# A change to a kernel

A Trainium2 kernel in raw Bass. Each change is traced through the code before it is run; then its result is given, and at the end why.

## The inputs

From the reference program:

~~~python
kernel_name = 'mk_prb_d1_jaxref_r8_855086'
_drawn_inputs = setup_inputs
def setup_inputs(seed: int=0):
    np.random.seed(seed)
    _w = jnp.asarray
    def _L0_attn_setup():
        import jax, jax.numpy as jnp
        import numpy as np
        DIM = 128
        NUM_HEADS = 16
        key = jax.random.key(seed)
        k_x, k_qw, k_qb, k_pw, k_pb = jax.random.split(key, 5)
        x = jax.random.normal(k_x, (2, 256, DIM), dtype=jnp.float32)
        s = 1.0 / np.sqrt(DIM)
        qkv_w = jax.random.uniform(k_qw, (3 * DIM, DIM), minval=-s, maxval=s, dtype=jnp.float32)
        qkv_b = jax.random.uniform(k_qb, (3 * DIM,), minval=-s, maxval=s, dtype=jnp.float32)
        proj_w = jax.random.uniform(k_pw, (DIM, DIM), minval=-s, maxval=s, dtype=jnp.float32)
        proj_b = jax.random.uniform(k_pb, (DIM,), minval=-s, maxval=s, dtype=jnp.float32)
        return {'x': x, 'qkv_w': qkv_w, 'qkv_b': qkv_b, 'proj_w': proj_w, 'proj_b': proj_b}
    _L0_attn_in = _L0_attn_setup()
    def _L0_ffn_setup():
        import jax, jax.numpy as jnp
        import numpy as np
        B, T, D, H, E, TOPK = (2, 256, 128, 512, 8, 2)
        def sq_relu(x):
            return jnp.square(jax.nn.relu(x))
        key = jax.random.key(seed)
        ks = jax.random.split(key, 6)
        s = 0.02
        return {'x': jax.random.normal(ks[0], (B, T, D), dtype=jnp.float32), 'W_router': jax.random.normal(ks[1], (D, E), dtype=jnp.float32) * s, 'W_up': jax.random.normal(ks[2], (E, D, H), dtype=jnp.float32) * s, 'W_down': jax.random.normal(ks[3], (E, H, D), dtype=jnp.float32) * s, 'W_sh_up': jax.random.normal(ks[4], (D, H), dtype=jnp.float32) * s, 'W_sh_down': jax.random.normal(ks[5], (H, D), dtype=jnp.float32) * s}
    _L0_ffn_in = _L0_ffn_setup()
    _d = {'L0_attn_x': _L0_attn_in['x'], 'L0_attn_qkv_w': _L0_attn_in['qkv_w'], 'L0_attn_qkv_b': _L0_attn_in['qkv_b'], 'L0_attn_proj_w': _L0_attn_in['proj_w'], 'L0_attn_proj_b': _L0_attn_in['proj_b'], 'L0_ffn_W_router': _L0_ffn_in['W_router'], 'L0_ffn_W_up': _L0_ffn_in['W_up'], 'L0_ffn_W_down': _L0_ffn_in['W_down'], 'L0_ffn_W_sh_up': _L0_ffn_in['W_sh_up'], 'L0_ffn_W_sh_down': _L0_ffn_in['W_sh_down']}
    _x0 = _d['L0_attn_x']
    _d['L0_attn_x'] = jax.random.normal(jax.random.fold_in(jax.random.key(seed), 1), (16, 256, 128), dtype=_x0.dtype)
    del _x0
    return _d
def setup_inputs(seed=0):
    import zlib
    import numpy as np
    out = dict(_drawn_inputs(seed))
    spreads = {}
    factors = {'L0_ffn_W_router': 3.229, 'L0_ffn_W_up': 3.105, 'L0_ffn_W_down': 2.84}
    for name, (base, spread) in spreads.items():
        noise = np.random.default_rng([zlib.crc32(name.encode()), seed]).standard_normal(out[name].shape)
        drawn = base * np.exp(spread * noise) if base else spread * noise
        out[name] = jnp.asarray(drawn.astype(out[name].dtype))
    for name, factor in factors.items():
        out[name] = (out[name] * factor).astype(out[name].dtype)
    return out
~~~

## The kernel

This version passes the check below. Parts that the changes do not touch are left out, as marked.

~~~python
from contextlib import ExitStack
import concourse.bass as bass
from concourse import mybir
F32 = mybir.dt.float32
F32R = mybir.dt.float32r
I32 = mybir.dt.int32
ALU = mybir.AluOpType
ACT = mybir.ActivationFunctionType
AX_X = mybir.AxisListType.X
P = 128
B, T, D = 16, 256, 128
NH, HD = 16, 8
QUADS, LANES = 4, 4
TT = T // P
TILES = B * TT
E, H = 8, 512
# ... lines 17 to 20 left out
SLOTS = 8
VW = 32
ONE = 2 * HD
CHUNK = 4
CHUNKS = TILES // CHUNK
POOLED = 3
PARTS = 3
TOP = 31
BANDS = 3
# ... lines 30 to 57 stand in the diff
        up_lo = sb("up_lo", [P, H], F32R)
        block_w = sb("block_w", [P, 4, H])
        block_hi = sb("block_hi", [P, 2, H], F32R)
        block_lo = sb("block_lo", [P, 2, H], F32R)
        block_relu = sb("block_relu", [P, 2, 2 * T])
# ... lines 63 to 69 left out
        ident = sb("ident", [P, P])
        bias = sb("bias", [P, 2])
        bias_rows = sb("bias_rows", [P, 2 * D])
        stats = sb("stats", [P, TILES, 6])
        mean_var = sb("mean_var", [P, TILES, 2])
        norms = sb("norms", [P, 4, TILES])
        chosen_rows = sb("chosen_rows", [P, 4, TILES])
        rank = sb("rank", [P, E])
        tile_counts = sb("tile_counts", [P, 6, E])
        tile_starts = sb("tile_starts", [P, TILES])
        block_index = sb("block_index", [1, PAIRS])
        block_expert = sb("block_expert", [1, PAIRS])
# ... lines 82 to 87 stand in the diff
        resid = sb("resid", [P, 2, TT * D])
        early = sb("early", [P, EARLY, TT * D])
        later = sb("later", [P, 2, TILES * E])
        same = sb("same", [P, E])
        part_hi = sb("part_hi", [P, 2, 2, T], F32R)
# ... lines 93 to 102 left out
        attn_T = sb("attn_T", [P, T])
        relu_T = sb("relu_T", [P, 2 * T])
        hidden_T = sb("hidden_T", [P, HC, T])
        rows = probs[0:1].rearrange("p a b -> p (a b)")
# ... lines 107 to 114 stand in the diff
        tile_sums = gathered[:, 0, 2:4, :]
        counts = down_w[:, LATE:].rearrange("p e c d -> p (e c d)")[:, 6 * TILES * E:7 * TILES * E + E]
        def table(k):
            w = TILES * E
            return down_w[:, LATE:].rearrange("p e c d -> p (e c d)")[:, k * w:k * w + w].rearrange("p (t e) -> p t e", e=E)
        sbank = bank("sbank", 2)
# ... lines 121 to 124 left out
        fbank = bank("fbank")
        s_half = [sbank[:, 512 * k:512 * k + 512] for k in range(2)]
        t_half = [tbank[:, 512 * k:512 * k + 512] for k in range(2)]
        tokens_loaded = [sem(f"tokens_loaded{c}") for c in range(5)]
# ... lines 129 to 157 left out
        dve_link = sem("dve_link")
# ... lines 159 to 165 left out
        counts_kept = sem("counts_kept")
        chosen_ready = sem("chosen_ready")
# ... lines 168 to 174 stand in the diff
        pair_lo_ready = sem("pair_lo_ready")
        block_up_done = sem("block_up_done")
        block_relu_ready = sem("block_relu_ready")
        block_squared = sem("block_squared")
        pair_down_done = sem("pair_down_done")
        result_ready = sem("result_ready")
# ... lines 181 to 186 stand in the diff
        qk_projected = sem("qk_projected")
        qk_hi_ready = sem("qk_hi_ready")
# ... lines 189 to 198 left out
        batch_added = sem("batch_added")
# ... lines 200 to 215 left out
        stored = sem("stored")
        def wait(eng, s, n):
            if n > 0:
                eng.wait_ge(s, n)
# ... lines 220 to 228 left out
        def steps(step, eng):
            for p in (-1, 0, 1, 2):
                step(p, 0, p)
            rounds = (PAIRS - 4) // 4
            with eng.Fori(0, rounds) as i:
                for c in range(3, 7):
                    step(i * 4 + c, i, c)
            for p in range(3 + 4 * rounds, PAIRS + 1):
                step(p, 0, p)
        def has(p):
            return not isinstance(p, int) or 0 <= p < PAIRS
        block = ctx.enter_context(nc.Block())
        @block.sync
        def _(sp):
# ... lines 243 to 249 stand in the diff
                sp.dma_start(dst, src).then_inc(weights_loaded[k], 16)
            tokens(1, 4, 12)
            tokens(2, 12, 20)
            sp.dma_start(rawsh, w_sup).then_inc(shared_up_loaded, 16)
            tokens(3, 20, 26)
            tokens(4, 26, 32)
            sp.dma_start(down_w[:, 0], w_sdown.rearrange("(c p) d -> p c d", p=P)).then_inc(shared_down_loaded, 16)
            rows_of = wprojT.rearrange("(n g q d) c -> n q g d c", n=2, g=2, q=LANES)
            for n in range(2):
                for q in range(LANES):
                    for g in range(2):
                        to = 64 * n + 16 * q + HD * g
                        sp.dma_start(wproj[to:to + HD], rows_of[n, q, g]).then_inc(weights_loaded[4], 16)
            sp.wait_ge(bands_set, 2)
            def residual(b):
                sp.dma_start(resid[:, b % 2, :].rearrange("p (t d) -> p t d", t=TT),
                             xv[:, b * TT:b * TT + TT, :]).then_inc(resid_loaded[b % 2], 16)
            def place(c, dst, src, part):
                sp.dma_start(dst[part::4, c % BANDS, :, :].bitcast(F32), src.bitcast(F32)).then_inc(bands_placed[c % 2], 16)
            def bands(c):
                r = c % 2
                sp.wait_ge(qk_hi_ready, c + 1)
                if c == 1:
                    sp.wait_ge(slots_zeroed, 32)
                wait(sp, scores_T_done, (c - BANDS + 1) * SLOTS)
# ... lines 275 to 278 left out
                sp.wait_ge(qk_lo_ready, c + 1)
                place(c, q_bands, part_lo[:, r, 0, :], 1)
                place(c, k_bands, part_lo[:, r, 1, :], 2)
            def maxima(c, n):
                sp.wait_ge(max_rows_ready, 2 * c + n + 1)
# ... lines 284 to 294 stand in the diff
                    maxima(b + 1, 0)
                    if b != ROUTED_AT:
# ... lines 297 to 302 stand in the diff
            up_rows = w_up.rearrange("e p h -> (e p) h")
            def load_w(q, slot):
                sp.reg_load(row, block_up[0:1, bass.ds(q, 1)])
# ... lines 306 to 327 stand in the diff
                residual(ROUTED_AT + 1)
                for q in range(2):
                    load_next(q, q)
                rounds = (PAIRS - 8) // 4
# ... lines 332 to 343 stand in the diff
                    if b == 4:
                        sp.wait_ge(places_ready, 2)
                    for e in {1: range(2), 2: range(2, 4), 4: range(4, 6), 5: range(6, 8)}[b]:
                        sp.dma_start(down_w[:, e + 1], w_down[e].rearrange("(c p) d -> p c d", p=P)).then_inc(down_loaded, 16)
                if b == 6:
                    for q in range(4):
# ... lines 350 to 356 stand in the diff
        def _(pool):
            nc.gpsimd.memset(ident[:], 0.0).then_inc(ident_ready, 1)
            pool.wait_ge(ident_ready, 1)
            nc.gpsimd.affine_select(out=ident[:], in_=ident[:], compare_op=ALU.not_equal, fill=1.0, base=0,
                                    pattern=[[-1, P]], channel_multiplier=1).then_inc(ident_ready, 1)
# ... lines 362 to 365 left out
            def selectors():
                nc.gpsimd.memset(sel, 1.0).then_inc(selectors_ready, 1)
                pool.wait_ge(selectors_ready, 1)
                nc.gpsimd.affine_select(out=sel[:, 0, :], in_=sel[:, 0, :], compare_op=ALU.is_gt, fill=0.0, base=0,
# ... lines 370 to 375 stand in the diff
                pool.wait_ge(resid_loaded[b % 2], 16 * (b // 2 + 1))
                x2 = resid[:, b % 2, :].rearrange("p (t d) -> p t d", t=TT)
                nc.gpsimd.tensor_tensor(x2, x2, bias_rows[:, D:].unsqueeze(1).to_broadcast([P, TT, D]),
                                        ALU.add).then_inc(resid_biased, 1)
# ... lines 380 to 400 stand in the diff
                nc.gpsimd.tensor_tensor(up_lo[:], src, up_hi[:].bitcast(F32), ALU.subtract).then_inc(up_lo_ready, 1)
            selectors()
            pool.wait_ge(shared_up_loaded, 16)
            split(rawsh)
# ... lines 405 to 411 stand in the diff
            for h in range(2):
                nc.gpsimd.tensor_copy(later[:, h, 0:TILES * E].rearrange("p (t e) -> p t e", e=E),
                                      same[:].unsqueeze(1).to_broadcast([P, TILES, E])).then_inc(later_ready, 1)
                pool.wait_ge(later_ready, 2 * h + 1)
                nc.gpsimd.affine_select(out=later[:, h, 0:TILES * E], in_=later[:, h, 0:TILES * E], compare_op=ALU.is_gt, fill=0.0,
                                        base=-P * h, pattern=[[1, TILES * E]], channel_multiplier=-1).then_inc(later_ready, 1)
            links = [0]
            def link(ins):
                links[0] += 1
                ins.then_inc(pool_link, 1)
                pool.wait_ge(pool_link, links[0])
            def place():
                spot, work, halves, spots = table(0), table(3), table(4), chosen_rows[:, 2, :].unsqueeze(2)
                pool.wait_ge(expert_starts_ready, 1)
                link(nc.gpsimd.tensor_tensor(spot, table(6), tile_counts[:, 4, :].unsqueeze(1).to_broadcast([P, TILES, E]), ALU.add))
                for k in range(2):
                    link(nc.gpsimd.tensor_tensor(work, spot, table(1 + k), ALU.mult))
                    link(nc.gpsimd.tensor_tensor(halves[:, :, 0:4], work[:, :, 0:4], work[:, :, 4:8], ALU.add))
                    link(nc.gpsimd.tensor_tensor(halves[:, :, 4:6], halves[:, :, 0:2], halves[:, :, 2:4], ALU.add))
                    link(nc.gpsimd.tensor_tensor(spots, halves[:, :, 4:5], halves[:, :, 5:6], ALU.add))
# ... lines 432 to 463 stand in the diff
                act.wait_ge(chunk_turned, c + 1)
                nc.scalar.activation(xT_hi[:, 512 * c:512 * c + 512], t_half[c % 2], ACT.Copy).then_inc(xT_hi_ready, 1)
            def roots(k, t0, t1):
                act.wait_ge(variances_ready, k)
# ... lines 468 to 474 stand in the diff
                if c == 1:
                    roots(2, CHUNK, 3 * CHUNK)
# ... lines 477 to 488 left out
            nc.scalar.activation(bias[:], wbank[:, 0:2], ACT.Copy)
            nc.scalar.activation(bias_rows[:], wbank[:, 128:384], ACT.Copy).then_inc(bias_ready, 1)
            act.wait_ge(bias_ready, 1)
# ... lines 492 to 500 stand in the diff
            def routing(b, j):
                if (b, j) == (0, 2):
                    act.wait_ge(logits_ready, CHUNKS)
                    nc.scalar.activation(table(0).rearrange("p t e -> p (t e)"), fbank[:, 0:TILES * E], ACT.Exp,
                                         scale=-1.0).then_inc(exp_logits_ready, 1)
                    act.wait_ge(exp_logits_ready, 1)
                    nc.scalar.activation(table(0), table(0), ACT.Identity, bias=1.0).then_inc(exp_logits_ready, 1)
                if (b, j) == (1, 0):
                    act.wait_ge(tile_sums_done, 1)
                    nc.scalar.activation(tile_sums.rearrange("p h d -> p (h d)"), fbank[:, 0:2 * P], ACT.Copy).then_inc(tile_sums_kept, 1)
                if (b, j) == (1, 1):
                    act.wait_ge(counted, 1)
                    nc.scalar.activation(counts, fbank[:, 0:TILES * E + E], ACT.Copy).then_inc(counts_kept, 1)
            def high_qk(c):
                act.wait_ge(qk_projected, c + 1)
                wait(act, bands_placed[c % 2], 96 * (c // 2))
                for qk in range(2):
                    ins = nc.scalar.activation(part_hi[:, c % 2, qk, :], pbank[:, qk * T:qk * T + T], ACT.Identity,
                                               bias=bias[:, qk:qk + 1])
                ins.then_inc(qk_hi_ready, 1)
            def keep_output(c, n):
                act.wait_ge(values_done, c * QUADS + 2 * n + 2)
# ... lines 523 to 579 left out
            def wait_any(s, n):
                if not isinstance(n, int) or n > 0:
                    act.wait_ge(s, n)
            def step(p, i, c):
                if has(p + 1):
                    act.wait_ge(block_w_loaded[(c + 1) % 4], i * 16 + ((c + 1) // 4 + 1) * 16)
                    wait_any(block_up_done, p * 2)
                    nc.scalar.activation(block_hi[:, (c + 1) % 2, :], block_w[:, (c + 1) % 4, :], ACT.Copy).then_inc(block_hi_ready, 1)
                if has(p):
                    for k in range(2):
                        act.wait_ge(block_up_done, p * 2 + (k + 1))
                        wait_any(block_squared, p * 2 + (k - 1))
                        nc.scalar.activation(block_relu[:, k, :], (t_half, (wbank[:], fbank[:]))[c % 2][k], ACT.Relu).then_inc(block_relu_ready, 1)
                if has(p + 1):
                    act.wait_ge(pair_turned, p + 2)
                    nc.scalar.activation(pair_hi[:].rearrange("p k d -> p (k d)"), s_half[0][:, 0:2 * P],
                                         ACT.Copy).then_inc(pair_hi_ready, 1)
# ... lines 597 to 603 stand in the diff
                body(b)
                after(b)
                if b == ROUTED_AT:
                    steps(step, act)
        @block.vector
        def _(dve):
            chain = [0]
            def link(ins):
                chain[0] += 1
                ins.then_inc(dve_link, 1)
# ... lines 614 to 620 stand in the diff
                    nc.vector.bn_aggr(mean_var[:, t, :], stats[:, t, :]).then_inc(dve_link, 1)
                chain[0] += t1 - t0
                dve.wait_ge(dve_link, chain[0])
                nc.vector.tensor_scalar(norms[:, 0, t0:t1], mean_var[:, t0:t1, 1], EPS, None, ALU.add).then_inc(variances_ready, 1)
            def inverse_roots(k, t0, t1):
# ... lines 626 to 630 left out
                link(nc.vector.tensor_scalar(w, w, -0.5, 1.5, ALU.mult, ALU.add))
                link(nc.vector.tensor_tensor(y, w, z, ALU.mult))
                nc.vector.scalar_tensor_tensor(out=z, in0=mean_var[:, t0:t1, 0], scalar=-1.0, in1=y, op0=ALU.mult,
                                               op1=ALU.mult).then_inc(rstd_ready, 1)
# ... lines 635 to 641 stand in the diff
                dve.wait_ge(xT_hi_ready, c + 1)
                cols = slice(512 * c, 512 * c + 512)
                nc.vector.tensor_tensor(xT_lo[:, cols], t_half[c % 2], xT_hi[:, cols].bitcast(F32),
                                        ALU.subtract).then_inc(xT_lo_ready, 1)
            def same_experts():
                dve.wait_ge(ident_ready, 2)
                nc.vector.tensor_reduce(same[:], ident[:].rearrange("p (k e) -> p e k", e=E), AX_X, ALU.add).then_inc(same_ready, 1)
            def prepare(c):
                if c == 1:
                    inverse_roots(2, CHUNK, 3 * CHUNK)
                    for k in range(2, 5):
                        dve.wait_ge(tokens_loaded[k], 16)
# ... lines 654 to 660 left out
            dve.wait_ge(tokens_loaded[0], 16)
# ... lines 662 to 672 left out
            for qk in range(2):
# ... lines 674 to 676 left out
                ins = nc.vector.tensor_tensor(l, w, h.bitcast(F32), ALU.subtract)
# ... lines 678 to 680 left out
            link(nc.vector.tensor_copy(wv_hi, wst[:, 2 * D:]))
            nc.vector.tensor_tensor(wv_lo, wst[:, 2 * D:], wv_hi.bitcast(F32), ALU.subtract)
            link(nc.vector.tensor_copy(w_hi[:, 0:E], wrouter[:]))
# ... lines 684 to 690 stand in the diff
            def choose(j):
                p, work, rest = table(0), table(3), table(4)
                wt = rank[:].unsqueeze(1).to_broadcast([P, TILES, E])
# ... lines 694 to 727 left out
            def place(j):
# ... lines 729 to 736 left out
                if j == 1:
                    for c in range(3):
                        step = 1 << c
# ... lines 740 to 752 left out
            def low_qk(c):
                dve.wait_ge(qk_hi_ready, c + 1)
                dve.wait_ge(bias_ready, 1)
                for qk in range(2):
                    ins = nc.vector.scalar_tensor_tensor(
# ... lines 758 to 776 left out
            def keep_values(c):
                dve.wait_ge(v_projected, c + 1)
                nc.vector.tensor_tensor(
# ... lines 780 to 782 left out
                    ALU.add).then_inc(v_ready, 1)
            def normalise(c, n):
                dve.wait_ge(out_turned, 2 * c + n + 1)
                wait(dve, attn_turned, c)
# ... lines 787 to 789 left out
                for t in range(TT):
                    ins = nc.vector.tensor_tensor(
                        attn[:, t, 64 * n:64 * n + 64].rearrange("p (q g d) -> p q g d", q=LANES, g=2),
                        m[:, t, :, 0:ONE].rearrange("p q (g d) -> p q g d", g=2),
                        recips[:, n, :].rearrange("p (t q g) -> p t q g", t=TT, q=LANES)[:, t].unsqueeze(3).to_broadcast([P, LANES, 2, HD]),
                        ALU.mult)
                ins.then_inc(attn_ready, 1)
            def add_batch(c):
# ... lines 798 to 824 stand in the diff
                    if (b, j) in TURN:
# ... lines 826 to 852 left out
            def wait_any(s, n):
                if not isinstance(n, int) or n > 0:
                    dve.wait_ge(s, n)
            def step(p, i, c):
                if has(p + 1):
                    dve.wait_ge(block_hi_ready, p + 2)
                    nc.vector.tensor_tensor(block_lo[:, (c + 1) % 2, :], block_w[:, (c + 1) % 4, :],
                                            block_hi[:, (c + 1) % 2, :].bitcast(F32), ALU.subtract).then_inc(block_lo_ready, 1)
                if has(p):
                    for k in range(2):
                        dve.wait_ge(block_relu_ready, p * 2 + (k + 1))
                        if k == 0:
                            wait_any(pair_down_done, p - 1)
                        nc.vector.tensor_tensor(hr[:, c % 2, 2 * k:2 * k + 2, :].rearrange("p c m -> p (c m)"), block_relu[:, k, :],
                                                block_relu[:, k, :], ALU.mult).then_inc(block_squared, 1)
                if has(p + 1):
                    dve.wait_ge(pair_hi_ready, p + 2)
                    nc.vector.tensor_tensor(pair_lo[:].rearrange("p k d -> p (k d)"), s_half[0][:, 0:2 * P],
                                            pair_hi[:].bitcast(F32).rearrange("p k d -> p (k d)"),
                                            ALU.subtract).then_inc(pair_lo_ready, 1)
            for b in ITERATIONS:
                body(b)
                if b == -1:
# ... lines 876 to 882 stand in the diff
        def _(pe):
# ... lines 884 to 887 left out
            def transposed(c):
# ... lines 889 to 892 left out
                else:
# ... lines 894 to 900 stand in the diff
                pe.wait_ge(xT_lo_ready, c + 1)
                for t in range(CHUNK * c, CHUNK * c + CHUNK):
                    cols = slice(t * P, t * P + P)
                    ins = three(fbank[:, t * E:t * E + WIDE], xT_hi[:, cols], xT_lo[:, cols], w_hi[:, 0:WIDE], w_lo[:, 0:WIDE])
# ... lines 905 to 927 left out
            def count():
                pe.wait_ge(tile_sums_kept, 1)
                pe.wait_ge(later_ready, 4)
                n = TILES * E
                nc.tensor.matmul(fbank[:, 0:n], sel[:, 0, :], chosen, start=True, stop=False)
                for h in range(2):
                    nc.tensor.matmul(fbank[:, 0:n], tile_sums[:, h, :], later[:, h, 0:n], start=False, stop=h == 1)
                for h in range(2):
                    ins = nc.tensor.matmul(fbank[:, n:n + E], tile_sums[:, h, :], same[:], start=h == 0, stop=h == 1)
                ins.then_inc(counted, 1)
# ... lines 938 to 1129 left out
            def wait_any(s, n):
                if not isinstance(n, int) or n > 0:
                    pe.wait_ge(s, n)
            experts = [pe.alloc_register(f"expert{r}") for r in range(2)]
            Dnf = down_w[:].rearrange("p e c d -> p (e c d)")
            def step(p, i, c):
                if has(p):
                    pe.wait_ge(pair_lo_ready, p + 1)
                    pe.wait_ge(block_lo_ready, p + 1)
                    wait_any(block_relu_ready, p * 2 - 2)
                    xh, xl = (a[:].rearrange("p k d -> p (k d)") for a in (pair_hi, pair_lo))
                    for m in range(HC):
                        o = (t_half, (wbank[:], fbank[:]))[c % 2][m // 2][:, m % 2 * T:m % 2 * T + T]
                        w = slice(m * P, m * P + P)
                        ins = three(o, block_hi[:, c % 2, w], block_lo[:, c % 2, w], xh, xl)
                        if m % 2:
                            ins.then_inc(block_up_done, 1)
# ... lines 1147 to 1153 stand in the diff
                    pe.wait_ge(block_squared, p * 2)
                    at = pe.snap(experts[(c - 1) % 2], min_val=H, max_val=E * H)
                    for k in range(2):
                        for m in range(HC):
                            ins = nc.tensor.matmul(pbank[:, k * D:k * D + D], hr[:, (c - 1) % 2, m, k * P:k * P + P],
                                                   Dnf[:, bass.ds(at + m * D, D)], start=m == 0, stop=m == HC - 1)
                    ins.then_inc(pair_down_done, 1)
                if has(p + 1):
                    pe.reg_load(experts[(c - 1) % 2], block_down[0:1, bass.ds(p + 1, 1)])
            def routed():
                pe.wait_ge(maxes_ready, (ROUTED_AT + 2) * SLOTS)
                pe.wait_ge(exps_ready, (ROUTED_AT + 1) * SLOTS)
                pe.wait_ge(qk_lo_ready, ROUTED_AT + 3)
                pe.wait_ge(v_ready, ROUTED_AT + 2)
                pe.wait_ge(attn_ready, 2 * ROUTED_AT + 1)
                pe.wait_ge(max_rows_ready, 2 * ROUTED_AT + 3)
                pe.wait_ge(batch_added, ROUTED_AT)
# ... lines 1171 to 1179 left out
def kernel(L0_attn_x, L0_attn_qkv_w, L0_attn_qkv_b, L0_attn_proj_w, L0_attn_proj_b, L0_ffn_W_router,
# ... lines 1181 to 1194 left out
    slots = nc.dram_tensor("slots", (NT * P, D), F32, kind="Internal").ap()
    results = nc.dram_tensor("results", (NT * P, D), F32, kind="Internal").ap()
    build(nc, *args, slots, results, out)
    return run_bass_kernel_spmd(nc, [arrays], core_ids=[0]).results[0]["out_0"]
~~~

## The check

Each version is built for the chip and then run in the instruction-level simulator with its race detector on. The run must end, and the outputs must be finite and agree with the reference within bounds. A version can fail by a data race, a semaphore race, a deadlock, NaN or inf, wrong values, a read of memory that it has not written, or a refusal by the build. The simulator fills memory that was never written with NaN and refuses most reads of bytes that still belong to an earlier tile. The race detector takes semaphore waits and drains, with what follows from them, as order. Queue order serves between TensorE's matmuls and transposes, except in the row-tile case below; on another engine it does not order a compute instruction's write after an earlier compute instruction's read, whatever the distance. It also counts as data races, when nothing orders them, two engines on one PSUM bank and 32-partition quadrant, reads included; two matmuls from different row tiles of one tiling mode into one bank and quadrant; and two Pool instructions in which different Q7 cores both read or both write the same 16 partitions, the cores being counted from each operand's start partition. A wait on an engine's compute instruction covers its earlier compute instructions. Most reads of SBUF or PSUM bytes last written under another tensor's name are refused, padding included.

## Change 1, to the kernel above

~~~diff
--- before.py
+++ after.py
@@ -30,28 +30,32 @@
 PAIRS = TILES + E - 1
 NT = 2 * PAIRS
 LATE = FFNS - 4
-ROUTED_AT = 8
+ROUTED_AT = 9
 TURN = {(-2, 3): 1, (-2, 5): 2, (-1, 0): 3, (-1, 2): 4, (-1, 4): 5, (-1, 6): 6, (-1, 7): 7}
 ROUTE = {(-2, 2): 0, (-1, 1): 1, (-1, 3): 2, (-1, 4): 3, (-1, 5): 4, (-1, 7): 5, (0, 0): 6, (0, 1): 7}
 CHOOSE = {(0, 3): (0, 1), (0, 4): (2,), (0, 5): (3,), (0, 6): (4,), (0, 7): (5,), (1, 0): (6,), (3, 0): (7,), (3, 3): (8,), (3, 5): (9,), (3, 6): (10,)}
 PLACE = {(1, 2): 0, (1, 3): 1, (2, 2): 2, (3, 2): 3, (4, 2): 4}
 FIRST = (1, 6)
-SHARE = (2, 1, 1, 1, 1, 1, 1, 1)
+W = 2 * TILES
+ROW = D + 1
 EARLY = 1
-GATHER = [(b, j) for b in range(ROUTED_AT + 1, B) for j in (0, 1, 2, 3, 3, 4, 5, 6, 7)]
-FINAL = {divmod(max(b * SLOTS + j + 3, (c + 2) * SLOTS), SLOTS): c for c, (b, j) in enumerate(GATHER[3::4])}
+ADDED = [(b, j) for b in range(ROUTED_AT + 1, ROUTED_AT + 5) for j in (1, 4, 7)] + [(B - 2, 2), (B - 1, 1)]
+ADD = {s: c for c, s in enumerate(ADDED)}
+LAST = len(ADDED)
+FINAL = {(B, 0): LAST}
 RING = 3
 WIDE = 256
 FILL = {(-2, 3): 22, (-1, 0): 16}
 def build(nc, x, wqkvT, bqkv, wprojT, bproj, w_router, w_up, w_down, w_sup, w_sdown, slots, results, out):
     with ExitStack() as ctx:
+        tagged = nc.dram_tensor("tagged", (NT * P, ROW), F32, kind="Internal").ap()
         def sb(name, shape, dt=F32):
             return ctx.enter_context(nc.sbuf_tensor(name, shape, dt))
         def bank(name, n=1):
             return ctx.enter_context(nc.psum_tensor(name, [P, 512 * n], F32))
         def sem(name):
             return ctx.enter_context(nc.semaphore(name))
-        X = sb("X", [P, TILES, D])
+        X = sb("X", [P, TILES, ROW])
         xT_hi = sb("xT_hi", [P, B * T], F32R)
         xT_lo = sb("xT_lo", [P, B * T], F32R)
         up_hi = sb("up_hi", [P, H], F32R)
@@ -82,6 +86,7 @@
         block_up = sb("block_up", [1, PAIRS], I32)
         block_down = sb("block_down", [1, PAIRS], I32)
         place_of = sb("place_of", [P, 2, TILES], I32)
+        block_tags = sb("block_tags", [P, 4, 2], I32)
         pair_hi = sb("pair_hi", [P, 2, P], F32R)
         pair_lo = sb("pair_lo", [P, 2, P], F32R)
         gathered = sb("gathered", [P, RING, 2 * TT, D])
@@ -107,8 +112,9 @@
         sel = gathered[:, 0, 0:2, :]
         rawsh = out_raw[:].rearrange("p n t -> p (n t)")
         wst = gathered[:, 1].rearrange("p a d -> p (a d)")[:, 0:3 * D]
-        xs = [a.rearrange("p (k d) -> p k d", d=D)[:, 2 * k:2 * k + 2]
-              for a in (gathered[:, 1].rearrange("p a d -> p (a d)"), relu_T[:]) for k in range(2)]
+        homes = gathered[:, 1:3].rearrange("p r a d -> p (r a d)")
+        xs = [a.rearrange("p (k d) -> p k d", d=ROW) for a in
+              (homes[:, 0:2 * ROW], homes[:, 2 * ROW:4 * ROW], homes[:, 4 * ROW:6 * ROW], relu_T[:, 0:2 * ROW])]
         hr = probs[:, 0:2].rearrange("p r (c m) -> p r c m", c=HC)
         ys = gathered[:, 0]
         last_hidden = block_w[:].rearrange("p r (c m) -> p (r c) m", m=T)[:, 0:HC]
@@ -168,7 +174,10 @@
         counted = sem("counted")
         block_expert_ready = sem("block_expert_ready")
         places_ready = sem("places_ready")
-        scattered = [sem("scattered0"), sem("scattered1")]
+        scattered = [[sem(f"scattered{r}_{t}") for t in range(TT)] for r in range(2)]
+        tags_set = sem("tags_set")
+        tags_moved = sem("tags_moved")
+        tags_kept = sem("tags_kept")
         pair_loaded = [sem(f"pair_loaded{c}") for c in range(4)]
         pair_turned = sem("pair_turned")
         pair_hi_ready = sem("pair_hi_ready")
@@ -181,6 +190,7 @@
         result_stored = [sem("result_stored0"), sem("result_stored1")]
         rows_gathered = [sem(f"rows_gathered{c}") for c in range(RING)]
         batch_final = sem("batch_final")
+        late_final = sem("late_final")
         first_expert_added = sem("first_expert_added")
         resid_loaded = [sem("resid_loaded0"), sem("resid_loaded1")]
         resid_biased = sem("resid_biased")
@@ -243,7 +253,7 @@
             xv = x.rearrange("b (t p) d -> p (b t) d", p=P)
             ov = out.rearrange("b (t p) d -> p (b t) d", p=P)
             def tokens(k, t0, t1):
-                sp.dma_start(X[:, t0:t1, :], xv[:, t0:t1, :]).then_inc(tokens_loaded[k], 16)
+                sp.dma_start(X[:, t0:t1, 0:D], xv[:, t0:t1, :]).then_inc(tokens_loaded[k], 16)
             tokens(0, 0, 4)
             for k, (dst, src) in enumerate(((wst[:], wqkvT), (rows[0:1, 0:384], bqkv), (rows[0:1, 384:512], bproj),
                                             (wrouter[:], w_router))):
@@ -284,11 +294,23 @@
                 sp.dma_start(q_bands[TOP::32, c % BANDS, 2 * n:2 * n + 2, :].bitcast(F32),
                              max_rows[:, n, :].bitcast(F32)).then_inc(maxes_placed[n], 16)
             def store(c):
-                sp.wait_ge(batch_final, c + 1)
-                sp.dma_start(ov[:, c * TT:c * TT + TT, :], X[:, c * TT:c * TT + TT, :]).then_inc(stored, 16)
+                if c < LAST:
+                    sp.wait_ge(batch_final, c + 1)
+                else:
+                    sp.wait_ge(late_final, c - LAST + 1)
+                sp.dma_start(ov[:, c * TT:c * TT + TT, :], X[:, c * TT:c * TT + TT, 0:D]).then_inc(stored, 16)
+            def gather(c):
+                wait(sp, batch_final, c - RING + 1)
+                rows_ = results[1:1 + W * P, :].rearrange("(p w) d -> p w d", w=W)
+                sp.dma_start(gathered[:, c % RING], rows_[:, c * 2 * TT:(c + 1) * 2 * TT, :]).then_inc(rows_gathered[c % RING], 16)
             def body(b):
                 if has_values(b):
                     maxima(b, 1)
+                if b == ROUTED_AT + 1:
+                    for r in range(2):
+                        sp.wait_ge(result_stored[r], 32 * ((PAIRS + 1 - r) // 2))
+                    for c in range(RING):
+                        gather(c)
                 if has_projections(b):
                     bands(b + 2)
                 if has_maxima(b):
@@ -297,6 +319,10 @@
                         wait(sp, batch_added, b)
                         residual(b + 1)
                 for j in range(SLOTS):
+                    if (b, j) in ADD:
+                        store(ADD[b, j])
+                        if ADD[b, j] + RING < B:
+                            gather(ADD[b, j] + RING)
                     if (b, j) in FINAL:
                         store(FINAL[b, j])
             row = sp.alloc_register("expert_row")
@@ -306,22 +332,20 @@
                 sp.dma_start(block_w[:, slot, :], up_rows[bass.ds(sp.snap(row, min_val=0, max_val=(E - 1) * P), P), :]
                              ).then_inc(block_w_loaded[slot], 16)
             def routed():
-                sp.wait_ge(scattered[0], 16 * TILES)
-                sp.wait_ge(scattered[1], 16 * TILES)
+                for r in range(2):
+                    for t in range(TT):
+                        sp.wait_ge(scattered[r][t], 16 * B)
                 def load(q, slot):
-                    rows_ = slots[bass.ds(q * 2 * P, 2 * P), :].rearrange("(k p) d -> p k d", p=P)
+                    rows_ = tagged[bass.ds(q * 2 * P, 2 * P), :].rearrange("(k p) d -> p k d", p=P)
                     sp.dma_start(xs[slot], rows_).then_inc(pair_loaded[slot], 16)
                 def load_next(q, slot):
                     sp.wait_ge(pair_turned, q + 1)
+                    sp.wait_ge(tags_kept, q + 1)
                     load(q + 4, slot)
                     sp.wait_ge(block_lo_ready, q + 1)
                     load_w(q + 4, slot)
-                def store_result(q, r):
-                    sp.wait_ge(result_ready, q + 1)
-                    rows_ = results[bass.ds(q * 2 * P, 2 * P), :].rearrange("(k p) d -> p k d", p=P)
-                    sp.dma_start(rows_, ys[:, 2 * r:2 * r + 2, :]).then_inc(result_stored[r], 16)
                 for q in range(4):
-                    if q == 2:
+                    if q == 3:
                         sp.wait_ge(batch_projected, ROUTED_AT)
                     load(q, q)
                 sp.wait_ge(batch_added, ROUTED_AT)
@@ -332,12 +356,8 @@
                 with sp.Fori(0, rounds) as i:
                     for c in range(2, 6):
                         load_next(i * 4 + c, c % 4)
-                        store_result(i * 4 + (c - 2), c % 2)
                 for q in range(2 + 4 * rounds, PAIRS - 4):
                     load_next(q, q % 4)
-                    store_result(q - 2, q % 2)
-                for q in range(PAIRS - 6, PAIRS):
-                    store_result(q, q % 2)
             for b in ITERATIONS:
                 body(b)
                 if b in (1, 2, 4, 5):
@@ -350,7 +370,7 @@
                         load_w(q, q)
                 if b == ROUTED_AT:
                     routed()
-            for c in range(len(FINAL), B):
+            for c in range(LAST + 1, B):
                 store(c)
             sp.wait_ge(stored, 16 * B)
         @block.gpsimd
@@ -370,6 +390,8 @@
                                         pattern=[[1, P]], channel_multiplier=-1).then_inc(selectors_ready, 1)
                 nc.gpsimd.iota(tile_starts[:], pattern=[[2 * P, TILES]], base=0, channel_multiplier=0,
                                allow_small_or_imprecise_dtypes=True).then_inc(selectors_ready, 1)
+                nc.gpsimd.iota(X[:, :, D], pattern=[[2, TILES]], base=1, channel_multiplier=W,
+                               allow_small_or_imprecise_dtypes=True).then_inc(tags_set, 1)
                 nc.gpsimd.iota(block_index[:], pattern=[[1, PAIRS]], base=0, channel_multiplier=0,
                                allow_small_or_imprecise_dtypes=True).then_inc(selectors_ready, 1)
             def add_bias(b):
@@ -380,21 +402,42 @@
             def after_scores(b, j):
                 pool.wait_ge(scores_T_done, b * SLOTS + j + 1)
             def dispatch(n):
-                t, k = n // 2, n % 2
-                r, c = t // TT % 2, t // TT // 2
-                if n % (2 * TT) == 0 and c:
-                    pool.wait_ge(scattered[r], 64 * c)
+                c, k, t = n // 4, n // 2 % 2, n % 2
+                tile, arrived = c * TT + t, scattered[c % 2][t]
+                if k == 0:
+                    wait(pool, arrived, 32 * (c // 2))
+                else:
+                    pool.wait_ge(arrived, 32 * (c // 2) + 16)
+                    nc.gpsimd.tensor_scalar(X[:, tile, D:ROW], X[:, tile, D:ROW], 1.0, None, ALU.add).then_inc(tags_moved, 1)
+                    pool.wait_ge(tags_moved, tile + 1)
                 pool.indirect_dma_start(
-                    out=slots, out_offset=bass.IndirectOffsetOnAxis(ap=place_of[:, k, t:t + 1], axis=0),
-                    in_=X[:, t, :], in_offset=None).then_inc(scattered[r], 16)
-            def collect(n):
-                c, k, t = n // 4, n // 2 % 2, n % 2
-                if n % 4 == 0 and c >= RING:
-                    pool.wait_ge(batch_final, c - RING + 1)
-                pool.indirect_dma_start(
-                    out=gathered[:, c % RING, k * TT + t, :], out_offset=None, in_=results,
-                    in_offset=bass.IndirectOffsetOnAxis(ap=place_of[:, k, c * TT + t:c * TT + t + 1], axis=0),
-                ).then_inc(rows_gathered[c % RING], 16)
+                    out=tagged, out_offset=bass.IndirectOffsetOnAxis(ap=place_of[:, k, tile:tile + 1], axis=0),
+                    in_=X[:, tile, :], in_offset=None).then_inc(arrived, 16)
+            def add_rows(c):
+                pool.wait_ge(rows_gathered[c % RING], 16 * (c // RING + 1))
+                pool.wait_ge(batch_added, max(c + 1, 5))
+                rows_ = gathered[:, c % RING].rearrange("p (t k) d -> p t k d", k=2)
+                weights = chosen_rows[:, 0:2, c * TT:c * TT + TT].rearrange("p k t -> p t k").unsqueeze(3).to_broadcast([P, TT, 2, D])
+                link(nc.gpsimd.tensor_tensor(rows_, rows_, weights, ALU.mult))
+                own = X[:, c * TT:c * TT + TT, 0:D]
+                before = early[:, c, :].rearrange("p (t d) -> p t d", t=TT) if c < EARLY else own
+                link(nc.gpsimd.tensor_tensor(own, before, rows_[:, :, 0, :], ALU.add))
+                nc.gpsimd.tensor_tensor(own, own, rows_[:, :, 1, :], ALU.add).then_inc(batch_final, 1)
+            def step(p, i, c):
+                if has(p + 1):
+                    pool.wait_ge(pair_loaded[(c + 1) % 4], i * 16 + ((c + 1) // 4 + 1) * 16)
+                    if not isinstance(p, int) or p >= 3:
+                        pool.wait_ge(result_stored[(c - 1) % 2], i * 64 + (c - 1) // 2 * 32)
+                    nc.gpsimd.tensor_copy(block_tags[:, (c + 1) % 4, :], xs[(c + 1) % 4][:, :, D]).then_inc(tags_kept, 1)
+                if has(p - 1):
+                    pool.wait_ge(result_ready, p)
+                    pool.wait_ge(tags_kept, p)
+                    for k in range(2):
+                        if k and has(p + 1):
+                            pool.wait_ge(block_up_done, p * 2 + 4)
+                        pool.indirect_dma_start(
+                            out=results, out_offset=bass.IndirectOffsetOnAxis(ap=block_tags[:, (c - 1) % 4, k:k + 1], axis=0),
+                            in_=ys[:, (c - 1) % 2 * 2 + k, :], in_offset=None).then_inc(result_stored[(c - 1) % 2], 16)
             def split(src):
                 nc.gpsimd.tensor_copy(up_hi[:], src).then_inc(up_hi_ready, 1)
                 pool.wait_ge(up_hi_ready, 1)
@@ -405,7 +448,7 @@
             pool.wait_ge(rstd_ready, 3)
             for c in range(CHUNKS - POOLED, CHUNKS):
                 for t in range(CHUNK * c, CHUNK * c + CHUNK):
-                    ins = nc.gpsimd.tensor_scalar(X[:, t, :], X[:, t, :], mean_var[:, t, 0:1], norms[:, 1, t:t + 1],
+                    ins = nc.gpsimd.tensor_scalar(X[:, t, 0:D], X[:, t, 0:D], mean_var[:, t, 0:1], norms[:, 1, t:t + 1],
                                                   ALU.subtract, ALU.mult)
                 ins.then_inc(pooled_ready, 1)
             pool.wait_ge(same_ready, 1)
@@ -432,32 +475,25 @@
                     nc.gpsimd.tensor_copy(place_of[:, k, :], chosen_rows[:, 2, :]).then_inc(places_ready, 1)
                     pool.wait_ge(places_ready, k + 1)
             pool.wait_ge(bias_ready, 1)
-            sent, fetched = 0, 0
+            pool.wait_ge(tags_set, 1)
+            sent = 0
             for b in range(B):
                 if b < 2:
                     add_bias(b)
                 if b == FIRST[0]:
                     place()
                     pool.wait_ge(slots_zeroed, 32)
-                if b == ROUTED_AT + 1:
-                    for r in range(2):
-                        pool.wait_ge(result_stored[r], 16 * ((PAIRS + 1 - r) // 2))
                 for j in range(SLOTS):
                     if b > 1 and j == 3:
                         add_bias(b)
-                    for k in range(SHARE[j]):
-                        if FIRST <= (b, j) < (ROUTED_AT + 1, 0) and sent < 2 * TILES:
-                            if k == 0:
-                                after_scores(b, j)
-                            dispatch(sent)
-                            sent += 1
-                    if b > ROUTED_AT:
+                    if (b, j) >= FIRST and sent < 2 * TILES:
                         after_scores(b, j)
-                        for _ in range(GATHER.count((b, j))):
-                            collect(fetched)
-                            fetched += 1
-            for n in range(fetched, 4 * B):
-                collect(n)
+                        dispatch(sent)
+                        sent += 1
+                    if (b, j) in ADD:
+                        add_rows(ADD[b, j])
+                if b == ROUTED_AT:
+                    steps(step, pool)
         @block.scalar
         def _(act):
             def high_part(c):
@@ -468,7 +504,7 @@
                 nc.scalar.activation(norms[:, 1, t0:t1], norms[:, 0, t0:t1], ACT.Sqrt).then_inc(roots_ready, 1)
             def standardise(c):
                 for t in range(CHUNK * c, CHUNK * c + CHUNK):
-                    ins = nc.scalar.activation(X[:, t, :], X[:, t, :], ACT.Identity, bias=norms[:, 2, t:t + 1],
+                    ins = nc.scalar.activation(X[:, t, 0:D], X[:, t, 0:D], ACT.Identity, bias=norms[:, 2, t:t + 1],
                                                scale=norms[:, 1, t:t + 1])
                 ins.then_inc(scaled_ready, 1)
             def prepare(c):
@@ -492,9 +528,9 @@
             def after(b):
                 if b == -2:
                     act.wait_ge(bands_set, 2)
-                    some, all_ = 2 * QUADS * T, NT * D
+                    some, all_ = 2 * QUADS * T, NT * ROW
                     src = q_bands[:, 1:3].rearrange("p c g t -> p (c g t)").bitcast(F32)
-                    dst = slots.rearrange("(p t) d -> p (t d)", p=P)
+                    dst = tagged.rearrange("(p t) d -> p (t d)", p=P)
                     act.dma_start(dst[:, 0:4 * some].rearrange("p (n w) -> p n w", w=some),
                                   src.unsqueeze(1).to_broadcast([P, 4, some])).then_inc(slots_zeroed, 16)
                     act.dma_start(dst[:, 4 * some:], src[:, 0:all_ - 4 * some]).then_inc(slots_zeroed, 16)
@@ -597,7 +633,7 @@
                 if has(p - 1):
                     r = (c - 1) % 2
                     act.wait_ge(pair_down_done, p)
-                    wait_any(result_stored[r], i * 32 + (c - 1) // 2 * 16)
+                    wait_any(result_stored[r], i * 64 + (c - 1) // 2 * 32)
                     nc.scalar.activation(ys[:, 2 * r:2 * r + 2, :].rearrange("p k d -> p (k d)"), pbank[:, 0:2 * D],
                                          ACT.Copy).then_inc(result_ready, 1)
             for b in ITERATIONS:
@@ -614,7 +650,7 @@
                 dve.wait_ge(dve_link, chain[0])
             def statistics(t0, t1):
                 for t in range(t0, t1):
-                    nc.vector.bn_stats(stats[:, t, :], X[:, t, :]).then_inc(dve_link, 1)
+                    nc.vector.bn_stats(stats[:, t, :], X[:, t, 0:D]).then_inc(dve_link, 1)
                 chain[0] += t1 - t0
                 dve.wait_ge(dve_link, chain[0])
                 for t in range(t0, t1):
@@ -635,7 +671,7 @@
                 dve.wait_ge(rstd_ready, k)
             def standardise(c):
                 for t in range(CHUNK * c, CHUNK * c + CHUNK):
-                    ins = nc.vector.tensor_scalar(X[:, t, :], X[:, t, :], mean_var[:, t, 0:1], norms[:, 1, t:t + 1],
+                    ins = nc.vector.tensor_scalar(X[:, t, 0:D], X[:, t, 0:D], mean_var[:, t, 0:1], norms[:, 1, t:t + 1],
                                                   ALU.subtract, ALU.mult)
                 ins.then_inc(tokens_ready, 1)
             def low_part(c):
@@ -684,7 +720,6 @@
             nc.vector.tensor_tensor(w_lo[:, 0:E], wrouter[:], w_hi[:, 0:E].bitcast(F32), ALU.subtract).then_inc(wrouter_split, 1)
             dve.wait_ge(tokens_loaded[1], 16)
             statistics(CHUNK, 3 * CHUNK)
-            Xf = X[:].rearrange("p t d -> p (t d)")
             def bc(ap):
                 return ap.unsqueeze(2).to_broadcast([P, TILES, E])
             ends = tile_counts[:, 3, :]
@@ -798,27 +833,29 @@
                 dve.wait_ge(batch_projected, c + 1)
                 dve.wait_ge(resid_biased, c + 1)
                 if c >= EARLY:
-                    dve.wait_ge(scattered[c % 2], (c // 2 + 1) * 64)
+                    for t in range(TT):
+                        dve.wait_ge(scattered[c % 2][t], (c // 2 + 1) * 32)
                 if c < B - 1:
-                    nc.vector.tensor_tensor(early[:, c, :] if c < EARLY else Xf[:, c * TT * D:(c + 1) * TT * D], fbank[:, 0:T],
-                                            resid[:, c % 2, :], ALU.add).then_inc(batch_added, 1)
+                    sums = early[:, c, :].rearrange("p (t d) -> p t d", t=TT) if c < EARLY else X[:, c * TT:c * TT + TT, 0:D]
+                    nc.vector.tensor_tensor(sums, fbank[:, 0:T].rearrange("p (t d) -> p t d", t=TT),
+                                            resid[:, c % 2, :].rearrange("p (t d) -> p t d", t=TT), ALU.add).then_inc(batch_added, 1)
                 else:
-                    nc.vector.tensor_tensor(X[:, c * TT:c * TT + TT, :], sbank[:].rearrange("p (t w) -> p t w", t=TT)[:, :, 0:D],
+                    nc.vector.tensor_tensor(X[:, c * TT:c * TT + TT, 0:D], sbank[:].rearrange("p (t w) -> p t w", t=TT)[:, :, 0:D],
                                             resid[:, c % 2, :].rearrange("p (t d) -> p t d", t=TT), ALU.add).then_inc(batch_added, 1)
             def first_expert(c):
                 dve.wait_ge(batch_added, c + 1)
-                dve.wait_ge(rows_gathered[c % RING], (c // RING + 1) * 64)
+                dve.wait_ge(rows_gathered[c % RING], (c // RING + 1) * 16)
                 for t in range(TT):
-                    o = X[:, c * TT + t, :]
-                    nc.vector.scalar_tensor_tensor(out=o, in0=gathered[:, c % RING, t, :], scalar=chosen_rows[:, 0, c * TT + t:c * TT + t + 1],
-                                                   in1=early[:, c, t * D:t * D + D] if c < EARLY else o, op0=ALU.mult, op1=ALU.add).then_inc(first_expert_added, 1)
+                    o = X[:, c * TT + t, 0:D]
+                    nc.vector.scalar_tensor_tensor(out=o, in0=gathered[:, c % RING, 2 * t, :], scalar=chosen_rows[:, 0, c * TT + t:c * TT + t + 1],
+                                                   in1=o, op0=ALU.mult, op1=ALU.add).then_inc(first_expert_added, 1)
             def second_expert(c):
-                dve.wait_ge(first_expert_added, (c + 1) * TT)
+                dve.wait_ge(first_expert_added, (c - LAST + 1) * TT)
                 for t in range(TT):
-                    o = X[:, c * TT + t, :]
-                    ins = nc.vector.scalar_tensor_tensor(out=o, in0=gathered[:, c % RING, TT + t, :], scalar=chosen_rows[:, 1, c * TT + t:c * TT + t + 1],
+                    o = X[:, c * TT + t, 0:D]
+                    ins = nc.vector.scalar_tensor_tensor(out=o, in0=gathered[:, c % RING, 2 * t + 1, :], scalar=chosen_rows[:, 1, c * TT + t:c * TT + t + 1],
                                                          in1=o, op0=ALU.mult, op1=ALU.add)
-                ins.then_inc(batch_final, 1)
+                ins.then_inc(late_final, 1)
             def body(b):
                 F, A, N, Q = has_end(b), has_values(b), has_maxima(b), has_projections(b)
                 for j in range(SLOTS):
@@ -876,7 +913,7 @@
                     low_part(CHUNKS - 1)
                 if b == ROUTED_AT:
                     steps(step, dve)
-            for c in range(len(FINAL), B):
+            for c in range(LAST + 1, B):
                 first_expert(c)
                 second_expert(c)
         @block.tensor
@@ -894,7 +931,7 @@
                     pe.wait_ge(pooled_ready, c + 1 - (CHUNKS - POOLED))
                 wait(pe, xT_lo_ready, c - 1)
                 for t in range(CHUNK):
-                    ins = nc.tensor.transpose(t_half[c % 2][:, t * P:t * P + P], X[:, CHUNK * c + t, :], ident[:])
+                    ins = nc.tensor.transpose(t_half[c % 2][:, t * P:t * P + P], X[:, CHUNK * c + t, 0:D], ident[:])
                 ins.then_inc(chunk_turned, 1)
             def route(c):
                 pe.wait_ge(wrouter_split, 1)
@@ -1147,7 +1184,7 @@
                 if has(p + 1):
                     pe.wait_ge(pair_loaded[(c + 1) % 4], i * 16 + ((c + 1) // 4 + 1) * 16)
                     for k in range(2):
-                        ins = nc.tensor.transpose(s_half[0][:, k * P:k * P + P], xs[(c + 1) % 4][:, k, :], ident[:])
+                        ins = nc.tensor.transpose(s_half[0][:, k * P:k * P + P], xs[(c + 1) % 4][:, k, 0:D], ident[:])
                     ins.then_inc(pair_turned, 1)
                 if has(p - 1):
                     wait_any(result_ready, p - 1)
~~~

### Trace

1. Hunks in order.
 - Constants: `ROUTED_AT` 8→9, `W`=64, `ROW`=129, `ADDED`/`ADD`, `LAST`=14, `FINAL`={(16,0):14}. New DRAM `tagged`; `X` gains a column.
 - `block_tags` added; `xs` moved to 129-wide homes in `gathered[:, 1:3]` and `relu_T`.
 - Semaphores: `scattered` becomes 2×2; `tags_set`, `tags_moved`, `tags_kept` and `late_final` are new.
 - SP: `tokens`, `store`, `gather`, gather start at b=10, `routed` without `store_result`, tail.
 - Pool: tag iota, `dispatch`, `add_rows`, `step`, pooled standardise, main loop.
 - ACT: standardise, zero fill, `result_stored` wait. DVE: statistics, standardise, `Xf` gone, `add_batch`, the two expert functions, tail. PE: transposes read `0:D`.

2. Sizes. PAIRS=39, NT=78, so `tagged` has 9984 rows of 129. The fill views it as 128×10062: `some`=2048, the first DMA fills 8192 and the second 1870, which fits the 2048-wide source. Every tag column starts as 0. `homes` has 1024 elements and 6·129=774 are used; `relu_T` has 512 and 258 are used. SBUF grows by 128 B for `X` and 32 B for `block_tags`; the total cannot be formed.

3. Tags. The iota gives tile t, partition p the value 1+64p+2t; the second expert adds 1. The range is 1..8192, exact in fp32 and inside 9984 rows. `gather` views `results[1:8193]` as p, w with w = 4c+2t+k, matching `"p (t k) d"` in `add_rows` and `2 * t`, `2 * t + 1` on DVE. Each token and expert owns one slot, so rows 1..8192 are all written.

4. Dispatch. For c=0 the order is k0t0, k0t1, k1t0, k1t1. Before the tag is bumped, `pool.wait_ge(arrived, 32 * (c // 2) + 16)` proves that the first scatter finished reading. At c=15, k=1 this is 240, met by 7·32+16. `tags_moved` waits for tile+1, and tiles come in ascending order: 1, 2, ..., 32. SP waits for 16·16=256 on each of four semaphores, which is 8 batches × 32. Only one increment group is outstanding per semaphore, so no semaphore race appears.

5. Pace. Dispatch n falls on global slot 14+n; n=63 is slot 77=(9,5), before the steps at the end of b=9. Does `add_batch(1)` in iteration 2 now wait too long? Its last scatter, n=7, moves from (2,4) to (2,5). The slot of `add_batch` in the DVE body is left out, as are the PE lines. No printed line makes scores (2,5) depend on that add. Later batches have more room: batch 2 finishes at (3,1), batch 8 at (6,1). This stays a small open risk.

6. Tag column ownership. `tokens`, all standardise variants, `bn_stats` and `add_batch` touch `0:D` only. The iota increments `tags_set`, awaited before any dispatch. DVE overwrites batch c≥1 after both `scattered[c % 2][t]` reach (c//2+1)·32. Closed.

7. Pool `step`. p=-1: waits `pair_loaded[0]`≥16 and copies tags into slot 0. p=3 (i=0, c=3): waits `result_stored[0]`≥32, which is block 0, then reuses slot 0 for block 4. Middle p=20 (i=4, c=4): waits `result_stored[1]`≥256+32=288, nine odd blocks 1..17; slot 1 is rewritten for block 21, whose last user was 17. p=39: waits `result_ready`≥39 and `tags_kept`≥39, then sends block 38 with slot (39-1)%4=2, where p=37 wrote it. The ACT wait uses the same formula, so `ys` half r is free when rewritten. Counts are exact.

8. Does `pool.wait_ge(block_up_done, p * 2 + 4)` close a cycle? It asks for up matmuls of block p+1. Those need its tokens and weights from SP `load_next(p-3)`, which needs `tags_kept`≥p-2, already given. They also need the PE to pass step p, which needs `result_ready`≥p-1; ACT's result p-2 needs block p-4 stored, finished by an earlier Pool step. ACT's result p-1 needs block p-3, whose second scatter waited for 2p, block p-1. All edges go backwards. At p=37 the wait is 78=2·39; at 38 it is skipped. No deadlock.

9. `xs` reuse. `load_next` waits `pair_turned` and `tags_kept` at q+1, the PE and Pool readers. SP loads q=0..34 plus 4, ending at 38. Slot 3 alone lies in `relu_T`, and the `batch_projected` wait moved to q==3. Closed.

10. Gather. SP waits `result_stored[0]`≥640 and `[1]`≥608: 20 and 19 blocks at 32. Slots 0..2 then replace `ys` and `xs`, whose readers precede those stores. `gather(3)` waits `batch_final`≥1. `ADD` c=0..12 issues 3..15. For c=14 the ring count is 5·16=80, for c=15 96; both match.

11. `add_rows(0)` at (10,1) waits for `batch_added`≥5, later than `CHOOSE` at (3,6), so the weights are written. Links order the three Pool operations. c=11 at (13,7) wants 12, c=13 at (15,1) wants 14, one iteration behind the adds. Pool's `add_bias(10)` at (10,3) finds residual 10 loaded in `routed`. SP's `store` comes after its `bands` and residual for that b, so Pool is not held by it. `late_final` counts 1 and 2 for c=14 and 15; `first_expert_added` wants 2 and 4. Closed.

12. Padding slots. 9984-8192=1792 slots keep tag 0, so their rows go to `results` row 0. Does this race? The k=0 and k=1 scatters of a block, and scatters of neighbouring blocks, are not ordered by their completions: `block_up_done` says nothing of DMA completion. The Trainium skill's DMA page requires unique destination indices within one DMA; of duplicates only one write lands. Row 0 is never gathered, so whichever write lands is harmless to values. A detector that resolves each indirect row would see unordered writes on row 0; one that reports nothing for indirect writes would not. The kernel already issued unordered scatters into `slots`, with distinct rows, which does not separate the two cases. This remains the main risk.

13. Operands. Pool reads only SBUF: `tensor_copy` fp32→I32 was already used for `place_of`, and the 4-D multiply matches shapes [P,2,2,128]. The indirect source X[:, tile, :] has 129 fp32, the row length of `tagged`. The zero fill and `slots_zeroed`≥32 precede dispatch.

14. Weighing. Counts, buffers and values agree. The riskiest new access is the scatter of padding rows to row 0; its value effect is closed by `results[1:1 + W * P, :]`, its race status only by how index values are followed. The forecast is a pass, with a data race as the leading alternative and the pacing of batch 1 behind it.

Verdict before the run: it passes the check (chance of passing: 66 in 100).

### Result

The version failed with a data race.

~~~text
RaceCondition: Single-core race (core 0)
WRITE(results) without proper synchronization with prior op WRITE(results) that updates result_stored0 to 80, but this WRITE only waited on result_stored0 >= 64. Both are SDMA packets (numbered per (queue, engine) ring, over the whole run, in the order their producers registered them): prior is packets on SWDGE queue 0 (qPoolDynamic) engines 13,14,15 (#72 on engine 0); current is packets on SWDGE queue 0 (qPoolDynamic) engines 0,1,2,3,4,5,6,7,8,9,10,11,12,13,14,15 (#73 on engine 0): the two DMAs spray these bytes over their engines differently (or the simulator does not know which engine moves [cut]
Prior Instruction I-1188 :  PL DMACopy out=[dt.float32@results_set:[[128, 9984], [1, 128]]] in=[dt.float32@gathered_set:[[1536, 128], [1, 128]], dt.int32@block_tags_set:[[8, 128], [1, 1]], R[Pool_last_index_1186]] queue=qPoolDynamic mode=Copy oob_is_err=True cce_op=AluOpType.bypass single_packet=False ant_dge_precooked=False  update:S[result_stored0]+=16
Current Instruction I-1196 :  PL DMACopy out=[dt.float32@results_set:[[128, 9984], [1, 128]]] in=[dt.float32@gathered_set+128:[[1536, 128], [1, 128]], dt.int32@block_tags_set+1:[[8, 128], [1, 1]], R[Pool_last_index_1194]] queue=qPoolDynamic mode=Copy oob_is_err=True cce_op=AluOpType.bypass single_packet=False ant_dge_precooked=False  update:S[result_stored0]+=16
~~~

## Trying a fix

Step 12 found this fault: tag 0 in padding rows. The message, cut after the engines, names block 4: its k=0 scatter raises `result_stored0` to 80, and its k=1 scatter follows with only 64 awaited. Each scatter must await its predecessor, within a block and across blocks.

~~~diff
--- before.py
+++ after.py
@@ -434,4 +434,8 @@
                     pool.wait_ge(tags_kept, p)
                     for k in range(2):
+                        if k:
+                            pool.wait_ge(result_stored[(c - 1) % 2], i * 64 + (c - 1) // 2 * 32 + 16)
+                        elif not isinstance(p, int) or p >= 2:
+                            pool.wait_ge(result_stored[c % 2], i * 64 + c // 2 * 32)
                         if k and has(p + 1):
                             pool.wait_ge(block_up_done, p * 2 + 4)
~~~

At p=5 the new waits are 64 on `result_stored1` and 80 on `result_stored0`; at p=39 they are 608 and 624. Each counts only scatters already issued, so no cycle arises and every write of row 0 is ordered. Duplicates inside one DMA remain, but block 4's k=0 scatter held them on engines 13 to 15 unreported. The chief risk is a later fault, in the gathers or `add_rows`, that this one hid. Chance of passing: 80 in 100.

The patched version passed the check.

The run confirms that a wait before each scatter ends the reported race; the patched version was not run on a chip. It orders more than needed: "must await its predecessor" is too strong, as distinct rows for unused slots would also do. It gives up any overlap between result scatters. "every write of row 0 is ordered" is false: duplicates inside one DMA stay unordered. The cross-block wait was not tested alone.

## Why change 1 failed

Two DMAs on one queue are not ordered in their writes; a wait on the first one's completion orders them, as the Trainium skill's page "DMA: Bandwidth & Descriptors" says. Before the change, `store_result` wrote each block's own rows, so no two stores met. On a chip the unordered writes meet only in row 0, and `results[1:1 + W * P, :]` never reads it, so the output is unharmed (not run).

The trace in hindsight. Step 12 reached the right pair of writes, then left open whether the detector follows index values, and step 14 forecast a pass. The false step is that forecast. Step 12 is right that the scatters into `slots` do "not separate the two cases". The kernel's earlier `dispatch` waited only at `if n % (2 * TT) == 0 and c:`, so several scatters with `out=slots` were in flight with no order between them. A detector that takes the whole tensor as written would have refused them. One that resolves rows and one that reports nothing for indirect writes would both have passed them, since the rows from `place_of` are distinct. The run itself shows that rows are resolved: the scatter pairs of blocks 0 to 3 also had no completion wait between them and drew no report, while block 4's pair did.

The check also counts DRAM accesses that nothing orders, with no exemption for bytes that nobody reads. "Harmless to values" therefore could not close the step. The slot arithmetic in steps 4, 5, 7, 10 and 11 recounts correctly. The pacing risk of step 5 did not occur in the patched version, which keeps the same dispatch schedule.

To carry over. When a scatter by stored tags replaces plain stores, list the index that padding rows carry, and treat a shared dump row as a write conflict between any two scatters without a completion wait or an explicit Pool drain between them, even if it is never read. Unordered scatters that already pass on distinct rows show only that the detector does not take the whole tensor as written; they do not clear a shared row.
